# A change to a kernel

A Trainium2 kernel in raw Bass. Each change is traced through the code before it is run; then its result is given, and at the end why.

## The inputs

From the reference program:

~~~python
kernel_name = 'mk_gnn_ffn_d1_gnn_r8_9b7e7c'
~~~

The reference program's inputs, by name, type and shape:

~~~text
x: float32 [1250, 768]
src: int32 [21250]
dst: int32 [21250]
L0_gnn_W1: float32 [1024, 768]
L0_gnn_att_src1: float32 [8, 128]
L0_gnn_att_dst1: float32 [8, 128]
L0_gnn_b1: float32 [1024]
L0_gnn_W2: float32 [768, 1024]
L0_gnn_att_src2: float32 [1, 768]
L0_gnn_att_dst2: float32 [1, 768]
L0_gnn_b2: float32 [768]
L0_ffn_fc1_w: float32 [384, 768]
L0_ffn_fc1_b: float32 [384]
L0_ffn_fc2_w: float32 [768, 384]
L0_ffn_fc2_b: float32 [768]
L0_ffn_gate_pair: float32 [6, 2, 768]
L0_ffn_atom_in_w: float32 [5, 384, 768]
L0_ffn_atom_in_b: float32 [5, 384]
L0_ffn_atom_out_w: float32 [5, 768, 384]
L0_ffn_atom_out_b: float32 [5, 768]
L0_ffn_balance_bias: float32 [6, 2]
~~~

## The kernel

This version passes the check below. Parts that the changes do not touch are left out, as marked.

~~~python
from contextlib import ExitStack
import concourse.bass as bass
from concourse import mybir
F32 = mybir.dt.float32
F32R = mybir.dt.float32r
F16 = mybir.dt.float16
I32 = mybir.dt.int32
ACT = mybir.ActivationFunctionType
ALU = mybir.AluOpType
RMAX = bass.bass_isa.ReduceOp.max
N, D = 1250, 768
H, C = 8, 128
HC = H * C
FH = 384
NE = 21250
NP = 125
NT = N // NP
NG = NT // 2
GW = 2 * NP
# ... lines 20 to 30 left out
KD, KC, KF = D // 128, HC // 128, FH // 128
# ... lines 32 to 46 left out
PART = 0
# ... lines 48 to 57 left out
TURNED = 256
# ... lines 59 to 100 left out
def gnn_ffn_kernel(nc, x, src_cols, dst_cols, dst_rows, W1, W1T, as1T, ad1T, b1c, W2, W2T, as2T, ad2T,
# ... lines 102 to 107 left out
    ctx = ExitStack()
    with ctx:
        def sb(name, shape, dt=F32, where=ctx):
            return where.enter_context(nc.sbuf_tensor(name, shape, dt))
# ... lines 112 to 115 left out
        att1 = sb("att1", [C, 2, H])
        att2 = sb("att2", [128, 2, KD])
        attz = sb("attz", [C, H, 2 * H])
# ... lines 119 to 122 left out
        b1_sb = sb("b1_sb", [C, H])
# ... lines 124 to 128 left out
        w_ctx = ExitStack()
        w1n_sb = sb("w1n_sb", [C, H, D], F32, w_ctx)
        w_ctx.close()
        w_ctx = ExitStack()
        w2n_sb = sb("w2n_sb", [128, KD, HC], F32, w_ctx)
        w_ctx.close()
        w_ctx = ExitStack()
        atom_w = [sb(f"atom_w{i}", [128, KD * FH], F32, w_ctx) for i in range(2)]
        tok_ctx = ExitStack()
        gp = sb("gp", [NCLS, 2, D], F32, tok_ctx)
        tok_ctx.close()
        tok_ctx = ExitStack()
        bo = sb("bo", [NCLS, 2, D], F32, tok_ctx)
        tok_ctx.close()
        tok_ctx = ExitStack()
        cw = sb("cw", [NCLS, 2, D], F32, tok_ctx)
        tok_ctx.close()
        w_ctx.close()
        w_ctx = ExitStack()
        w2_sb = sb("w2_sb", [128, KC, D + 2], F32, w_ctx)
        w_ctx.close()
        w2_lo = sb("w2_lo", [128, KC, D + 2], F32R)
        two_ctx = ExitStack()
        h2_hi = sb("h2_hi", [NP, NT, D], F32R, two_ctx)
        x5 = sb("x5", [NP, D], F32, two_ctx)
        lo_ctx = ExitStack()
        h1Tt_lo = [sb(f"h1Tt_lo{p}", [C, H, NP], F32R, lo_ctx) for p in range(2)]
        rdT = [sb(f"rdT{p}", [C, H, NP], F32, lo_ctx) for p in range(2)]
        lo_ctx.close()
        atom_w.append(sb("atom_w2", [128, KD * FH], F32, two_ctx))
        whole = ExitStack()
        gT = sb("gT", [128, KF, GW], F32, whole)
        whole.close()
        gT_lo = sb("gT_lo", [128, KF, GW], F32R, two_ctx)
        tok_x = sb("tok_x", [NCLS, D], F32, two_ctx)
        tokT = sb("tokT", [128, KD, TOK], F32, two_ctx)
        two_ctx.close()
        early = ExitStack()
# ... lines 167 to 196 left out
        early.close()
        LC = sb("LC", [NP, NT, N])
        p1 = ExitStack()
# ... lines 200 to 204 left out
        hotr = [sb(f"hotr{w}", [CE, TRIP, GW, 2], F16, p1) for w in range(SUB)]
        LCw = [sb(f"LCw{p}", [NP, SUB * GW], F32, p1) for p in range(2)]
# ... lines 207 to 214 left out
        whole = ExitStack()
        w1_sb = sb("w1_sb", [128, KD, WH], F32, whole)
        whole.close()
# ... lines 218 to 220 left out
        whole = ExitStack()
        xT = [sb(f"xT{p}", [128, KD, NP], F32, whole) for p in range(2)]
        whole.close()
        xT_lo = [sb(f"xT_lo{p}", [128, KD, NP], F32R, p1) for p in range(2)]
        xT_first = sb("xT_first", [128, KD, NP], F32, p1)
        h1st = [sb(f"h1st{p}", [NP, HC], F32, p1) for p in range(2)]
        rows1 = sb("rows1", [H, 2, N], F32, p1)
        early_exp = sb("early_exp", [NP, 1], F32, p1)
        tile_rows = [sb(f"tile_rows{p}", [2 * H, NP], F32, p1) for p in range(2)]
        cols = [sb(f"cols{p}", [NP, 2 * H], F32, p1) for p in range(2)]
        p1.close()
# ... lines 232 to 237 stand in the diff
        nm = [sb(f"nm{q}", [NP, NT], F32, p3) for q in range(2)]
        den = [sb(f"den{q}", [NP, NT], F32, p3) for q in range(2)]
        dn = [sb(f"dn{q}", [NP, NT], F32, p3) for q in range(2)]
# ... lines 241 to 254 stand in the diff
        wrow2 = sb("wrow2", [2, HC], F32, once)
        once.close()
        hT = sb("hT", [C, H, N], F32, p3)
        p3.close()
        p4 = ExitStack()
        w2_ctx = ExitStack()
        w2_hi = sb("w2_hi", [128, KC, D + 2], F32R, w2_ctx)
        w2_ctx.close()
        x2 = [sb(f"x2_{j}", [NP, D], F32, p4) for j in range(2)]
        fc1_sb = sb("fc1_sb", [128, KD, FH], F32, p4)
        whole = ExitStack()
        fc2_sb = sb("fc2_sb", [128, KF, D], F32, whole)
        whole.close()
        fc2_lo = sb("fc2_lo", [128, KF, D], F32R, p4)
        pad5 = sb("pad5", [128, 16], F32, p4)
        hi_ctx = ExitStack()
        h1Tt_hi = [sb(f"h1Tt_hi{p}", [C, H, NP], F32R, hi_ctx) for p in range(2)]
        hi_ctx.close()
# ... lines 273 to 301 left out
        PT5_hi = sb("PT5_hi", [NP, NT, GW], F32R, p4)
        PT5_lo = sb("PT5_lo", [NP, NT, GW], F32R, p4)
# ... lines 304 to 306 left out
        gT_hi = sb("gT_hi", [128, KF, GW], F32R, p4)
        p4.close()
# ... lines 309 to 338 left out
        nadh_done, stt_done, max_done, nm_ready = (sem(n) for n in ("nadh_done", "stt_done", "max_done", "nm_ready"))
        exp_done, tb_full, tb_evac, agg_done = (sem(n) for n in ("exp_done", "tb_full", "tb_evac", "agg_done"))
        dn_done, rden_ready, rden_turned, rden_rows = (
            sem(n) for n in ("dn_done", "rden_ready", "rden_turned", "rden_rows"))
        agg_out, rden_stored, scaled, relu_done = (sem(n) for n in ("agg_out", "rden_stored", "scaled", "relu_done"))
# ... lines 344 to 364 left out
        hi_done, lo_done, tile_lo_done = sem("hi_done"), sem("lo_done"), sem("tile_lo_done")
        w1_hi_done, w1_lo_done, xT_lo_done = sem("w1_hi_done"), sem("w1_lo_done"), sem("xT_lo_done")
        raw_moved, lower_moved = sem("raw_moved"), [sem(f"lower_moved{p}") for p in range(2)]
        features_high, features_lower, lower_done = sem("features_high"), sem("features_lower"), sem("lower_done")
# ... lines 369 to 371 left out
        def _(sp):
# ... lines 373 to 413 left out
            def load_features(q, h):
                for a, b in ROWS:
                    sp.dma_start(h1s[q][a:b, :, :], h1_d[:, ds(h * C, C)].rearrange("(s p) c -> p s c", p=NP)[a:b, :, :]
# ... lines 417 to 434 left out
            for a, b in ROWS:
                sp.dma_start(h1s[0][a:b, 0:8, :], h1_d[0:FIRST, 0:C].rearrange("(s p) c -> p s c", p=NP)[a:b, :, :]
                             ).then_inc(head_first, 16)
            sp.wait_ge(h1_stored[0], TWO * NG)
            for a, b in ROWS:
                sp.dma_start(h1s[0][a:b, 8, :], h1_d[FIRST:FIRST + NP, 0:C][a:b, :]).then_inc(head_first, 16)
# ... lines 441 to 460 left out
            with sp.Fori(0, H // 2 - 1) as hh:
                for q in range(2):
                    if q == 1:
                        store_odd_first(hh)
                    sp.wait_ge(stt_done, NT * (2 * hh + q) + NT)
                    load_logits(q, 2 * hh + q + 2, 0)
                    (store_even, store_odd_last)[q](hh)
                    for b in range(1, 3):
                        sp.wait_ge(stt_done, NT * (2 * hh + q) + (NT + 2 * b))
                        load_logits(q, 2 * hh + q + 2, b)
                    sp.wait_ge(agg_done, NG * (2 * hh + q) + NG)
                    load_features(q, 2 * hh + q + 2)
                    sp.wait_ge(stt_done, NT * (2 * hh + q) + (NT + 6))
                    load_logits(q, 2 * hh + q + 2, 3)
                    sp.wait_ge(wattp, 3)
                    sp.wait_ge(stt_done, NT * (2 * hh + q) + (NT + 8))
                    load_w2(2 * hh + q)
# ... lines 478 to 483 stand in the diff
            sp.wait_ge(stt_done, NT * (H - 1))
            load_w2(H - 2)
            store_even(H // 2 - 1)
            sp.wait_ge(stt_done, NT * (H - 1) + 4)
            load_w2(H - 1)
            store_odd_first(H // 2 - 1)
            sp.wait_ge(rden_stored, 16 * (3 * H // 2 - 1))
# ... lines 491 to 561 left out
            for a, b in ROWS:
                sp.dma_start(out[N - GW + a:N - GW + b, :], x2f[0][a:b, :]).then_inc(out_stored[0], 16)
# ... lines 564 to 572 left out
        def _(pool):
# ... lines 574 to 592 left out
            def scale_by_sums(t):
                p = t % 2
                pool.wait_ge(sq_ready, t)
                pool.tensor_scalar(var[p][:, :], mv[p][:, 1:2], 1.0 / D, LN_EPS, ALU.mult, ALU.add).then_inc(rstd_ready, 1)
# ... lines 597 to 617 left out
            def add_bias(n):
                pool.wait_ge(x5_in, TWO * (n + 1))
                pool.tensor_tensor(x5[:, :], x5[:, :], b2_sb[0:NP, :], ALU.add).then_inc(xb_done, 1)
            def start_out(n):
# ... lines 622 to 624 left out
                pool.tensor_tensor(x2f[j][:, :], x2[j][:, :], fc2b_sb[0:NP, :], ALU.add).then_inc(x2f_done[j], 1)
            def after_x2(n):
                i, j = n // 2, n % 2
                pool.wait_ge(x2_done[j], i + 1)
                if n + 1 < NT:
                    load_x5(n + 1)
                pool.wait_ge(ln_step, 3 * n + 3)
                pool.tensor_tensor(rstd5[j][:, :], var5[j][:, :], powers[:, 0:1], ALU.pow).then_inc(rstd5_ready, 1)
                pool.wait_ge(y_ready, n + 1)
                if n > 0:
                    start_out(n - 1)
                if n + 1 < NT:
# ... lines 637 to 648 stand in the diff
            with pool.Fori(1, H // 2) as hh:
                for kk in range(2 * NG):
                    lower_by_sum(hh, kk)
            pool.wait_ge(agg_done, NG * H)
            pool.wait_ge(agg_out, NG * H)
            pool.memset(pick[:, :, :, :], 0.0).then_inc(pick_zero, 1)
            load_x5(0)
            pool.wait_ge(bias_in, 16 * 4)
# ... lines 657 to 665 left out
        def _(act):
# ... lines 667 to 669 left out
            act.activation(rstd[:, NT - 1:NT], tiny[:, :], ACT.Ln, bias=tiny[:, 0:1], scale=2.0)
# ... lines 671 to 674 left out
            act.dma_start(w1n_sb[:, :, :], W1.rearrange("(h c) d -> c h d", c=C)).then_inc(w1n_in, 16)
            def normalise(t):
# ... lines 677 to 679 left out
                act.activation(xn[p][:, :], xin[p][:, :], ACT.Identity, bias=nmr[p][:, 0:1],
                               scale=rstd[:, t:t + 1]).then_inc(xn_ready, 1)
            def first_turned():
                act.wait_ge(xt_full, 1)
                act.copy(xT_first[:, 0:4, :], bank[3][:, 0:4 * NP].rearrange("p (k n) -> p k n", k=4))
                act.copy(xT_first[:, 4:6, :], bank[4][:, 0:2 * NP].rearrange("p (k n) -> p k n", k=2)
                         ).then_inc(xT_ready, 1)
            def rows_turned(t):
# ... lines 688 to 691 left out
                act.copy(xT[p][:, 0:4, :], bank[3][:, 0:4 * NP].rearrange("p (k n) -> p k n", k=4))
                act.copy(xT[p][:, 4:6, :], bank[4][:, 0:2 * NP].rearrange("p (k n) -> p k n", k=2))
                act.copy(xT_hi[p][:, 0:4, :], bank[3][:, 0:4 * NP].rearrange("p (k n) -> p k n", k=4))
                act.copy(xT_hi[p][:, 4:6, :], bank[4][:, 0:2 * NP].rearrange("p (k n) -> p k n", k=2)
                         ).then_inc(xT_ready, 1)
            def log_counts(t):
                act.wait_ge(cnt_full, t + 1)
                freed(act, lc_stored[t % 2], TWO * (t // 2))
                for b in range(3):
                    c0, c1 = b * 2 * GW, min((b + 1) * 2 * GW, SUB * GW)
                    last = act.activation(LCw[t % 2][:, c0:c1], bank[b][0:NP, 0:c1 - c0], ACT.Ln,
                                          bias=tiny[:, 0:1], scale=2.0)
                last.then_inc(ln_done, 1)
            def features_out(t):
# ... lines 706 to 708 left out
                scale = 1.0
                if t in CENTRED:
                    act.wait_ge(rstd_ready, 2 * t + 1)
                    scale = rstd[:, t:t + 1]
                if t == NT - 1:
                    act.activation(h1s[0][:, t, :], bank[pieces[0][0]][0:NP, 0:C], ACT.Copy, scale=1.0
                                   ).then_inc(head_in[0], TWO)
                for b, c0, c1 in pieces:
                    c1 = min(c1, HC)
                    c = act.activation(h1st[t % 2][:, c0:c1], bank[b][0:NP, 0:c1 - c0], ACT.Copy, scale=scale)
                    if c0 != pieces[-1][1]:
                        c.then_inc(h1_piece, 1)
                if 0 < t < FUSED:
                    freed(act, rows_full, t - 1)
                    freed(act, col_done, t - 1)
                    c = act.activation(cols[t % 2][:, :], bank[5][0:NP, LOGIT0:LOGIT0 + 2 * H], ACT.Copy, scale=scale)
                c.then_inc(h1_out, 1)
            def centre_first():
                act.wait_ge(stat_step, 3)
                act.activation(xn[0][:, :], xin[0][:, :], ACT.Identity, bias=nmr[0][:, 0:1], scale=1.0).then_inc(xn_ready, 1)
            def means(t):
# ... lines 730 to 733 left out
                act.activation(xn[p][:, :], xin[p][:, :], ACT.Identity, bias=0.0, scale=1.0,
                               accum_out=mv[p][:, 0:1]).then_inc(mean_step, 1)
                act.wait_ge(mean_step, 2 * t - 1)
                act.activation(stats[p][:, 0, 0:1], mv[p][:, 0:1], ACT.Copy, scale=-1.0 / D).then_inc(mean_step, 1)
                act.wait_ge(mean_step, 2 * t)
            def centre(t):
                p = t % 2
                act.activation(xn[p][:, :], xin[p][:, :], ACT.Identity, bias=stats[p][:, 0, 0:1], scale=1.0
# ... lines 742 to 745 left out
            def squares(t):
                p = t % 2
                freed(act, rstd_ready, 2 * t - 4)
                act.activation(xn[p][:, :], xin[p][:, :], ACT.Square, bias=stats[p][:, 0, 0:1], scale=1.0,
# ... lines 750 to 760 left out
            for k in range(KD):
                act.wait_ge(w1_in[k // 2], 16)
                act.copy(w1_hi[:, k, 0:HC], w1_sb[:, k, 0:HC]).then_inc(w1_hi_done, 1)
# ... lines 764 to 776 left out
            for i in range(2, NT):
# ... lines 778 to 789 left out
                elif i + 2 < NT:
# ... lines 791 to 799 left out
            def exp(hh, k, first=False, last=False):
# ... lines 801 to 803 left out
                for j in range(2):
                    r, t = (2 * k + j) % 4, 2 * g + j
                    act.wait_ge(max_done, 2 * n + (j + 1))
                    e = act.activation(L[r][:, :], L[r][:, :], ACT.Exp, bias=nm[q][:, t:t + 1], scale=-1.0,
                                       accum_out=den[q][:, t:t + 1])
                e.then_inc(exp_done, 1)
            def evac(hh, k, first=False, last=False):
                lag = 1
                if (first and k < lag) or (last and k - lag >= 2 * NG):
                    return
                q, g, n, h = at(hh, k, lag)
                for b in range(5):
                    act.wait_ge(tb_full, NG * n + b + 1)
                    if b == 0 and not (first and k - lag < 2):
# ... lines 818 to 826 stand in the diff
                                 turned[0:NP, 0:2 * GW].rearrange("p (s n) -> p s n", s=2)).then_inc(tb_evac, 1)
            def part_higher(hh, k, first=False, last=False):
                if last or k % NG or (first and k == 0):
# ... lines 830 to 837 stand in the diff
                    return
                m, h, q, t0, t1 = b
                act.wait_ge(rden_turned, m + 1)
                freed(act, rden_stored, 16 * m)
                act.copy(rrow[0:t1 - t0, 0:NP], bank[4][0:t1 - t0, 0:NP]).then_inc(rden_rows, 1)
            def sums_out(hh, k, first=False, last=False):
                lag = 3
                if (first and k < lag) or (last and k - lag >= 2 * NG):
# ... lines 846 to 852 left out
                act.copy(hT[:, ds(h, 1), g * GW:(g + 1) * GW].rearrange("c h n -> c (h n)"),
                         bank[2 + (k - lag) % 2][:, 0:GW]).then_inc(agg_out, 1)
# ... lines 855 to 877 left out
            act.wait_ge(stt_done, NT * H)
            def w2_higher(ks):
                for k in ks:
                    act.copy(w2_hi[:, k, :], w2_sb[:, k, :]).then_inc(hi_done, 1)
            def finish(p, i):
                act.wait_ge(scaled, 2 * i + (p + 1))
                for h in range(H):
                    part = hT[:, h:h + 1, ds((2 * i + p) * NP, NP)].rearrange("c h n -> c (h n)")
                    r = act.activation(part, part, ACT.Relu, bias=b1_sb[:, h:h + 1], scale=1.0)
                r.then_inc(relu_done, 1)
            def tile_of_hT(p, i):
# ... lines 889 to 891 left out
                act.copy(h1Tt_hi[p][:, :, :], hT[:, :, ds((2 * i + p) * NP, NP)]).then_inc(tile_ready, 1)
            def h2_out(p, i):
                act.wait_ge(h2_full, 2 * i + (p + 1))
                for b in range(2):
                    c = act.copy(h2_hi[:, ds(2 * i + p, 1), b * HALF:(b + 1) * HALF].rearrange("p t n -> p (t n)"),
# ... lines 897 to 915 left out
            def slope_5(n):
# ... lines 917 to 921 left out
                act.activation(L5[j][:, :], as2[:, :], ACT.Identity, bias=nad2[:, n:n + 1], scale=SLOPE
                               ).then_inc(slope5, 1)
            def exp_5(n):
                j = n % 2
                act.wait_ge(nm_ready, n + 1)
                act.activation(L5[j][:, :], L5[j][:, :], ACT.Exp, bias=nm5[:, j:j + 1], scale=1.0,
                               accum_out=den5[:, j:j + 1]).then_inc(exp_done, 1)
            def evac_5(i, first=False):
                for b in range(5):
# ... lines 931 to 933 left out
                    act.copy(PT5_hi[:, 2 * b:2 * b + 2, :],
                             bank[T5BANK[i][b]][0:NP, 0:2 * GW].rearrange("p (s n) -> p s n", s=2)).then_inc(tb_evac, 1)
            def ffn_5(i, tokens=False):
                for c in range(3):
                    act.wait_ge(y_full, 3 * i + c + 1)
                    act.copy(yT[:, 2 * c:2 * c + 2, :, :], bank[YBANK[c]][:, 0:2 * GW]
                             .rearrange("p (k j n) -> p k j n", k=2, j=2)).then_inc(y_evac, 1)
                if tokens:
                    act.wait_ge(y_evac, 3)
                    act.copy(tokT[:, :, :], yT[:, :, 0, 0:TOK]).then_inc(tokT_done, 1)
                def gelu(to, m):
                    return act.activation(to[:, m, :], bank[6 + m // 2][:, (m % 2) * GW:(m % 2 + 1) * GW], ACT.Gelu,
                                          bias=fc1b_sb[:, m:m + 1], scale=1.0)
# ... lines 947 to 954 left out
            def ffn_last(j):
                columns = slice(j * NP, (j + 1) * NP)
                for c, (k0, k1) in enumerate(((0, 4), (4, KD))):
                    act.wait_ge(y_full, 3 * (NG - 1) + 2 * j + c + 1)
                    act.copy(yT[:, k0:k1, j, :], bank[LAST_YBANK[j][c]][:, 0:(k1 - k0) * NP]
                             .rearrange("p (k n) -> p k n", k=k1 - k0)).then_inc(y_evac, 1)
                act.wait_ge(ffn_full, 2 * (NG - 1) + (j - 1))
                for m in range(KF):
# ... lines 963 to 965 left out
                    for to in (gT_hi, gT):
                        g = act.activation(to[:, m, columns], bank[LAST_UP[j][m]][:, at0:at0 + NP], ACT.Gelu,
                                           bias=fc1b_sb[:, m:m + 1], scale=1.0)
                        if j == 1 or m == KF - 1:
                            g.then_inc(gelu_done if to is gT_hi else gelu_kept, 1)
            def split_fc2():
                act.wait_ge(ffn_in, 32)
                for m in range(KF):
                    act.copy(fc2_hi[:, m, :], fc2_sb[:, m, :]).then_inc(hi_done, 1)
            def units_out(part):
                for c in range(0, len(UNITS[part]), 4):
                    rows, at0 = TOK * min(4, len(UNITS[part]) - c), c // 4 * PIECE
                    last = act.copy(pre[0:rows, at0:at0 + PIECE], bank[7][0:rows, UNIT0 + at0:UNIT0 + at0 + PIECE])
                last.then_inc(pre_done, 1)
            def hidden_of_atoms(part):
                act.wait_ge(units_turned, part + 1)
                for c, u in enumerate(UNITS[part]):
                    at0 = TOK * (c % 4)
                    g = act.activation(hid[:, u, :], bank[c // 4][:, at0:at0 + NCLS], ACT.Gelu,
                                       bias=atom_b[:, u:u + 1], scale=1.0)
# ... lines 986 to 1031 left out
        def _(pe):
# ... lines 1033 to 1053 left out
            def count_edges(t, plan_of_t):
# ... lines 1055 to 1062 left out
                with pe.Fori(0, count) as c:
                    for w in range(SUB):
                        out = bank[w // 2][0:NP, (w % 2) * GW:(w % 2 + 1) * GW]
# ... lines 1066 to 1118 left out
            def products(t, parts=(0, 1, 2), pieces=None, count=None):
# ... lines 1120 to 1124 left out
                for part, (rows, weights) in enumerate(((xT_hi, w1_hi), (xT_hi, w1_lo), (xT_lo, w1_hi))):
# ... lines 1126 to 1129 left out
                    for b, c0, c1 in pieces or (THIRDS if t < FUSED else LAST_HALVES if t == NT - 1 else HALVES):
                        if part == 0 and b == 6:
                            pe.wait_ge(h1_piece, 2 * t - 1)
                        elif part == 0 and b == 4:
                            pe.wait_ge(row1_out, 2)
                        elif part == 0 and b == 7 and t < NT - 1:
                            pe.wait_ge(h1_piece, 2 * t)
                        elif part == 0:
# ... lines 1138 to 1217 left out
            def turn_bank(hh, k, b, first=False, last=False):
# ... lines 1219 to 1226 left out
                if first and k - lag in (1, 2):
                    if turned_bank(first, k - lag, b) == 7:
                        pe.wait_ge(h1_out, NT)
                    elif last_in(k - lag, b):
                        pe.wait_ge(tb_evac, NG * (n - 1) + last_in(k - lag, b))
                elif b == 0 and not (first and k == lag):
                    pe.wait_ge(tb_evac, NG * n)
                if b == PART // 2 and not (first and k - lag <= NG):
# ... lines 1235 to 1243 left out
            def aggregate(hh, k, first=False, last=False):
# ... lines 1245 to 1249 left out
                pe.wait_ge(tb_evac, NG * n + NG)
                if first and k == lag:
                    pe.wait_ge(head_first, 2 * TWO)
                elif g == 0:
                    pe.wait_ge(head_in[q], TWO * (hh + 1))
                if not (first and k - lag < 2):
                    pe.wait_ge(agg_out, n + -1)
                sums = bank[2 + p][:, 0:GW]
                plain = first and k - lag < NG
# ... lines 1259 to 1276 stand in the diff
                if b is None:
                    return
                m, h, q, t0, t1 = b
                pe.wait_ge(rden_ready, m + 1)
                if not (first and k == NG):
                    pe.wait_ge(rden_rows, m)
                if first and k == NG + LATE // 2:
# ... lines 1284 to 1316 left out
            pe.wait_ge(tb_evac, NG * NG * H)
# ... lines 1318 to 1350 left out
            for k in range(KC):
                mm = pe.matmul(bank[6][0:NP, 0:GW], watt2[:, k, 0:1].to_broadcast([128, NP]), hT[:, k, N - GW:N],
# ... lines 1353 to 1358 left out
            def turn_5(i, b):
# ... lines 1360 to 1363 left out
                elif b >= 3:
                    pe.wait_ge(t5_evac, 5 * i + (b - 2))
                elif b == 2:
                    pe.wait_ge(x2_done[0], i)
                elif i > 1:
# ... lines 1369 to 1387 left out
            def add_5(i, j, b, term, sources):
                rows, features = TERMS[term]
                for s in sources:
                    if j == 0 and b == 0 and s % 2 == 0 and term != "hl":
                        if term == "hh":
                            pe.wait_ge(tb_evac, TURNED_BANKS + 5 * i + s // 2 + 1)
# ... lines 1394 to 1428 left out
            def turn_y(i):
                pe.wait_ge(y_ready, 2 * i + 2)
                for c in range(3):
                    if c == 2:
                        freed(pe, out_done[1], i)
                    elif i < NG - 1:
                        pe.wait_ge(t5_evac, 5 * i + (9 + c))
                    elif c == 0:
# ... lines 1437 to 1458 left out
            def ffn_up(i, part=None):
# ... lines 1460 to 1463 left out
                for m in range(KF):
                    for k in range(KD):
                        mm = pe.matmul(bank[6 + m // 2][:, (m % 2) * GW:(m % 2 + 1) * GW],
# ... lines 1467 to 1520 left out
            def ffn_down_last():
                terms = ((gT_hi, fc2_hi, gelu_done, 2 * (NG - 1) + 1), (gT_hi, fc2_lo, None, 0),
                         (gT_lo, fc2_hi, gelu_lower, NG))
                for ms in ((0, 1), (2,)):
                    for b in range(2):
                        for part, (rows, weights, made, before) in enumerate(terms):
                            for m in ms:
                                if made is not None and b == 0:
                                    pe.wait_ge(made, before + m + 1)
                                mm = pe.matmul(bank[down_bank(NG - 1, 1) + b][0:NP, 0:HALF], rows[:, m, NP:GW],
# ... lines 1531 to 1575 left out
        def _(dve):
            def first_statistics():
# ... lines 1578 to 1586 left out
                dve.tensor_scalar(var[0][:, :], mv[0][:, 1:2], LN_EPS, None, ALU.add).then_inc(stat_step, 1)
# ... lines 1588 to 1594 left out
            for j in range(2):
                s = dve.tensor_scalar(a2[:, j, :], tlo[:, :], float(WD - 1), cmin[:, j:j + 1], ALU.add, ALU.is_ge)
# ... lines 1597 to 1616 left out
            dve.tensor_scalar(qa[:, :], srcf[:, :], 1.0 / GW, 0.5 / GW - 0.5, ALU.mult, ALU.add).then_inc(edge_step, 1)
            dve.wait_ge(edge_step, 2)
            dve.tensor_scalar(qb[:, :], qa[:, :], 1.5 * 2.0 ** 23, None, ALU.add).then_inc(edge_step, 1)
            dve.wait_ge(edge_step, 3)
            dve.tensor_scalar(qc[:, :], qb[:, :], -1.5 * 2.0 ** 23, None, ALU.add).then_inc(edge_step, 1)
# ... lines 1622 to 1626 left out
            dve.scalar_tensor_tensor(r16[:, 0:NCH], qc[:, :], -float(GW), srcf[:, :], ALU.mult, ALU.add
                                     ).then_inc(edge_step, 1)
            dve.scalar_tensor_tensor(gcol[:, 0:NCH], dstf[:, :], float(SUB), qc[:, :], ALU.mult, ALU.add
# ... lines 1630 to 1641 left out
            then(dve.tensor_tensor(off[0][:, :, :], nf[:, :, :], wide(st), ALU.subtract))
            then(dve.tensor_scalar(flat(off[1]), flat(off[0]), 15.0, None, ALU.min))
            then(dve.tensor_tensor(sw[:, :, :], off[1][:, :, :], wide(st), ALU.add))
            then(dve.tensor_tensor(flat(need[0]), last, flat(sw), ALU.subtract))
            then(dve.tensor_scalar(flat(need[1]), flat(need[0]), 1.0 / VISIT, (VISIT // 2 - NCH) / VISIT, ALU.mult, ALU.add))
            then(dve.tensor_scalar(flat(need[2]), flat(need[1]), 1.5 * 2.0 ** 23, None, ALU.add))
            then(dve.tensor_scalar(flat(need[3]), flat(need[2]), -1.5 * 2.0 ** 23, 1.0, ALU.add, ALU.max))
            then(dve.tensor_reduce(run[0][:, 9:19], need[3][:, :, :], mybir.AxisListType.X, ALU.max))
            for i, shift in enumerate((1, 2, 4, 8)):
                then(dve.tensor_tensor(run[i + 1][:, 8:18], run[i][:, 8:18], run[i][:, 8 - shift:18 - shift], ALU.add))
            then(dve.scalar_tensor_tensor(trip[:, :], run[4][:, 8:18], 64.0, run[0][:, 9:19], ALU.mult, ALU.add))
            then(dve.scalar_tensor_tensor(trip2[:, :], st[:, :], 2.0 ** 15, trip[:, :], ALU.mult, ALU.add))
# ... lines 1654 to 1656 left out
            dve.tensor_scalar(packed[:, NT:2 * NT], trip2[:, :], NCH * 2.0 ** 15, None, ALU.add)
            then(dve.tensor_reduce(packed[:, 0:NT], offw[:, :, :], mybir.AxisListType.X, ALU.add))
            dve.tensor_copy(plan[:, :], packed[:, :]).then_inc(plan_ready, 1)
            def local_rows(t):
                dve.tensor_scalar(g16[t % 2][:, :], gcol[:, :], -float(t * SUB * NP), None, ALU.add).then_inc(g16_set, 1)
# ... lines 1662 to 1665 left out
            def one_hots(t, aways, trips):
# ... lines 1667 to 1670 left out
                with dve.Fori(0, count) as c:
                    for w in range(SUB):
# ... lines 1673 to 1675 left out
                        dve.tensor_tensor(hotr[w][:, :, :, :],
                                          iota2[:, 0:GW, :].unsqueeze(1).to_broadcast([CE, TRIP, GW, 2]),
                                          r16[:, ds(2 * pair, 2 * TRIP)].rearrange("p (q j) -> p q j", j=2)
                                          .unsqueeze(2).to_broadcast([CE, TRIP, GW, 2]), ALU.is_equal)
# ... lines 1680 to 1700 left out
            def rows_of(t):
                dve.wait_ge(rows_full, t + 1)
                turned = bank[4][0:H, TURNED:TURNED + NP]
                dve.tensor_copy(rows1[:, 0, t * NP:(t + 1) * NP], turned)
                dve.tensor_scalar(rows1[:, 1, t * NP:(t + 1) * NP], turned, SLOPE, None, ALU.mult).then_inc(rows_out, 1)
# ... lines 1706 to 1717 left out
            def rows_lower(t):
                p = t % 2
                dve.wait_ge(xT_ready, t + 1)
                dve.tensor_tensor(xT_lo[p][:, :, :], xT[p][:, :, :], xT_hi[p][:, :, :].bitcast(F32), ALU.subtract
# ... lines 1722 to 1759 left out
            for k in range(KD):
# ... lines 1761 to 1765 left out
                dve.tensor_tensor(w1_lo[:, k, 0:HC], w1_sb[:, k, 0:HC], w1_hi[:, k, 0:HC].bitcast(F32),
                                  ALU.subtract).then_inc(w1_lo_done, 1)
# ... lines 1768 to 1773 left out
            turned = bank[5][:, 256:256 + 2 * H * KD].rearrange("p (k c) -> p k c", k=KD)
            dve.tensor_copy(watt1[:, :, :], turned)
            dve.tensor_copy(w1_hi[:, :, HC:WH], turned).then_inc(watt_done, 1)
            dve.wait_ge(watt_done, 2)
            dve.tensor_tensor(w1_lo[:, :, HC:WH], turned, w1_hi[:, :, HC:WH].bitcast(F32), ALU.subtract
# ... lines 1779 to 1822 left out
            def reciprocals(hh, k, first=False, last=False):
# ... lines 1824 to 1828 left out
                dve.tensor_scalar(dn[q][:, t0:t1], den[q][:, t0:t1], EPS, None, ALU.add).then_inc(dn_done, 1)
                dve.wait_ge(dn_done, m + 1)
                dve.reciprocal(rden[q][:, t0:t1], dn[q][:, t0:t1]).then_inc(rden_ready, 1)
            def logits(hh, k, first=False, last=False):
# ... lines 1833 to 1843 left out
                for j in range(2):
# ... lines 1845 to 1847 left out
                    elif k == 1:
                        dve.wait_ge(lc_stored[0], TWO * NG)
                    dve.scalar_tensor_tensor(L[r][:, :], asb[q][0:NP, 1, :], nadh[q][:, t:t + 1], asb[q][0:NP, 0, :],
                                             ALU.add, ALU.max).then_inc(stt_done, 1)
                reciprocals(hh, k, first=first)
                for j in range(2):
                    r, t = (2 * k + j) % 4, 2 * g + j
                    dve.wait_ge(stt_done, 2 * n + (j + 1))
# ... lines 1856 to 1858 left out
                    dve.tensor_tensor_reduce(out=L[r][:, :], in0=L[r][:, :], in1=LC[:, t, :], scale=-1.0,
                                             scalar=-FLOOR, op0=ALU.add, op1=ALU.min,
                                             accum_out=nm[q][:, t:t + 1]).then_inc(max_done, 1)
            def lower_part(hh, k, first=False, last=False):
                lag = 1
                if (first and k - lag < NG) or (last and k - lag >= 2 * NG):
                    return
                q, g, n, h = at(hh, k, lag)
# ... lines 1867 to 1873 stand in the diff
                    dve.wait_ge(agg_done, n + -1)
                dve.tensor_tensor(PT_lo[p][:, :], bank[turned_bank(first, k - lag, PART // 2)][0:NP, 0:GW],
                                  PT_hi[p][:, 0, :].bitcast(F32), ALU.subtract).then_inc(lower_done, 1)
            def step(hh, k, **at_end):
                logits(hh, k, **at_end)
                if at_end.get("first") and k == 6:
                    wrow2_out()
                if at_end.get("first") and k == 7:
# ... lines 1882 to 1891 left out
            def w2_lower(ks):
                for k in ks:
                    dve.wait_ge(hi_done, k + 1)
                    dve.tensor_tensor(w2_lo[:, k, :], w2_sb[:, k, :], w2_hi[:, k, :].bitcast(F32), ALU.subtract
                                      ).then_inc(lo_done, 1)
            def scale(p, i):
# ... lines 1898 to 1903 left out
                by = rdA if isinstance(i, int) and i == 0 else rdT
                dve.tensor_tensor(part, part, by[p][:, :, :], ALU.mult).then_inc(scaled, 1)
            def finish(p):
                dve.wait_ge(scaled, p + 1)
                for h in range(H):
                    part = hT[:, h, p * NP:(p + 1) * NP]
                    r = dve.tensor_scalar(part, part, b1_sb[:, h:h + 1], 0.0, ALU.add, ALU.max)
# ... lines 1911 to 1914 left out
            for p in range(2):
                scale(p, 0)
# ... lines 1917 to 1920 left out
            def h2_out(p, i):
# ... lines 1922 to 1926 left out
                for b in range(2):
                    c = slice(b * HALF, (b + 1) * HALF)
                    s = dve.tensor_tensor(h2_lo[:, ds(t, 1), c].rearrange("p t n -> p (t n)"), bank[2 * p + b][0:NP, 0:HALF],
                                          h2_hi[:, ds(t, 1), c].rearrange("p t n -> p (t n)").bitcast(F32), ALU.subtract)
# ... lines 1931 to 1936 left out
            def tile_lower(p, i):
                dve.wait_ge(tile_ready, 2 * i + (p + 1))
                dve.tensor_tensor(h1Tt_lo[p][:, :, :], hT[:, :, ds((2 * i + p) * NP, NP)],
                                  h1Tt_hi[p][:, :, :].bitcast(F32), ALU.subtract).then_inc(tile_lo_done, 1)
            tile_lower(0, 0)
            tile_lower(1, 0)
            scale(0, 1)
            h2_out(0, 0)
            tile_lower(0, 1)
            scale(1, 1)
# ... lines 1947 to 1949 left out
            with dve.Fori(1, NG - 1) as i:
                scale(0, i + 1)
# ... lines 1952 to 1954 left out
                scale(1, i + 1)
# ... lines 1956 to 1958 left out
            row_of(bank[6], NT - 2, N - GW, GW)
            row_of(bank[5], NT - 1, N - GW - NP, NP)
            def lower_5(i):
                for b in range(5):
                    dve.wait_ge(tb_evac, TURNED_BANKS + 5 * i + b + 1)
                    dve.tensor_tensor(PT5_lo[:, 2 * b:2 * b + 2, :],
                                      bank[T5BANK[i][b]][0:NP, 0:2 * GW].rearrange("p (s n) -> p s n", s=2),
                                      PT5_hi[:, 2 * b:2 * b + 2, :].bitcast(F32), ALU.subtract).then_inc(t5_evac, 1)
            def reciprocals_5(i):
                dve.wait_ge(exp_done, NG * H + 2 * i + 2)
                dve.tensor_scalar(dn5[:, :], den5[:, :], EPS, None, ALU.add).then_inc(dn_done, 1)
                dve.wait_ge(dn_done, BATCHES + i + 1)
                dve.reciprocal(rden5[:, :], dn5[:, :]).then_inc(rden_ready, 1)
            def mask_5(n):
                j = n % 2
                dve.wait_ge(slope5, n + 1)
                dve.tensor_tensor(L5[j][:, :], L5[j][:, :], as2[:, :], ALU.max).then_inc(stt_done, 1)
                dve.wait_ge(stt_done, NT * H + n + 1)
                dve.wait_ge(lct_in, TWO * (n + 1))
                alone(dve)
                dve.tensor_tensor_reduce(out=L5[j][:, :], in0=L5[j][:, :], in1=LCt[:, :], scale=1.0,
                                         scalar=-3e38, op0=ALU.add, op1=ALU.max,
# ... lines 1981 to 1983 left out
            def norm_5(i, j, first=False):
# ... lines 1985 to 1990 left out
                for b in range(2):
                    c = slice(b * HALF, (b + 1) * HALF)
                    s = dve.scalar_tensor_tensor(x2[j][:, c], bank[2 + 2 * j + b][0:NP, 0:HALF], rden5[:, j:j + 1],
                                                 x5[:, c], ALU.mult, ALU.add)
# ... lines 1995 to 2003 left out
                dve.tensor_scalar(var5[j][:, :], mv5[j][:, 1:2], LN_EPS, None, ALU.add).then_inc(ln_step, 1)
# ... lines 2005 to 2007 left out
                dve.tensor_scalar(y5[j][:, :], x2[j][:, :], mv5[j][:, 0:1], rstd5[j][:, 0:1],
                                  ALU.subtract, ALU.mult).then_inc(y_ready, 1)
            def lower_gelu(i):
                dve.wait_ge(gelu_done, 2 * i + 1)
                dve.tensor_tensor(gT_lo[:, 0:2, :], gT[:, 0:2, :], gT_hi[:, 0:2, :].bitcast(F32), ALU.subtract)
                dve.wait_ge(gelu_kept, i + 1)
                dve.tensor_tensor(gT_lo[:, 2, :], gT[:, 2, :], gT_hi[:, 2, :].bitcast(F32), ALU.subtract
                                  ).then_inc(gelu_lower, 1)
            def lower_last(j):
                columns = slice(j * NP, (j + 1) * NP)
                for ms in (((0, 1, 2),), ((0,), (1,), (2,)))[j]:
                    dve.wait_ge(gelu_kept, NG + (0, ms[0] + 1)[j])
                    part = slice(ms[0], ms[-1] + 1)
                    dve.tensor_tensor(gT_lo[:, part, columns], gT[:, part, columns], gT_hi[:, part, columns].bitcast(F32),
                                      ALU.subtract).then_inc(gelu_lower, 1)
            def lower_fc2():
                for m in range(KF):
                    dve.wait_ge(hi_done, KC + m + 1)
                    dve.tensor_tensor(fc2_lo[:, m, :], fc2_sb[:, m, :], fc2_hi[:, m, :].bitcast(F32), ALU.subtract
                                      ).then_inc(lo_done, 1)
            def out_5(i, j):
                dve.wait_ge(ffn_full, 2 * i + (j + 1))
                dve.wait_ge(x2f_done[j], i + 1)
                for b in range(2):
# ... lines 2032 to 2034 left out
                    s = dve.tensor_tensor(x2f[j][:, c], bank[down_bank(i, j) + b][0:NP, 0:HALF], x2f[j][:, c], ALU.add)
# ... lines 2036 to 2045 left out
            def gate_logits():
# ... lines 2047 to 2049 left out
                for in0, in1, to in ((y, y, sq[:, 0:1]), (gp[:, 0, :], gp[:, 0, :], sq[:, 1:2]),
                                     (gp[:, 1, :], gp[:, 1, :], sq[:, 2:3]),
                                     (y, gp[:, 0, :], dots[:, 0:1]), (y, gp[:, 1, :], dots[:, 1:2])):
                    link(dve.tensor_tensor_reduce(out=x2f[1][0:NCLS, :], in0=in0, in1=in1, scale=1.0, scalar=0.0,
                                                  op0=ALU.mult, op1=ALU.add, accum_out=to))
# ... lines 2055 to 2059 left out
                link(dve.tensor_tensor(lg[0][:, :], lg[2][:, :], bal[:, :], ALU.add))
                link(dve.tensor_reduce(g1[0][:, :], lg[0][:, :], mybir.AxisListType.X, ALU.max))
                link(dve.tensor_scalar(lg[1][:, :], lg[0][:, :], g1[0][:, 0:1], None, ALU.subtract))
            def gate_weights():
                dve.wait_ge(gate_exp, 1)
                link(dve.tensor_reduce(g1[1][:, :], lg[2][:, :], mybir.AxisListType.X, ALU.add))
# ... lines 2066 to 2068 left out
                link(dve.tensor_scalar(g1[4][:, :], g1[3][:, :], -1.0, 1.0, ALU.mult, ALU.add))
# ... lines 2070 to 2072 left out
                for r, weight in ((0, g1[0]), (1, g1[5])):
                    link(dve.scalar_tensor_tensor(tok_x[:, :], bo[:, r, :], weight[:, 0:1], tok_x[:, :], ALU.mult, ALU.add))
# ... lines 2075 to 2081 left out
            def add_route(r, used, weight):
# ... lines 2083 to 2087 left out
                return dve.scalar_tensor_tensor(tok_x[:, :], cw[:, r, :], weight[:, 0:1], tok_x[:, :],
                                                ALU.mult, ALU.add)
# ... lines 2090 to 2187 left out
~~~

## The check

Each version is built for the chip and then run in the instruction-level simulator with its race detector on. The run must end, and the outputs must be finite and agree with the reference within bounds. A version can fail by a data race, a semaphore race, a deadlock, NaN or inf, wrong values, a read of memory that it has not written, or a refusal by the build. The simulator fills memory that was never written with NaN and refuses most reads of bytes that still belong to an earlier tile.

## Change 1, to the kernel above

~~~diff
--- before.py
+++ after.py
@@ -232,6 +232,9 @@
         p3 = ExitStack()
         asb = [sb("asb0", [128, 2, N], F32, p3), None]
         L = [sb(f"L{r}", [NP, N], F32, p3) for r in range(4)]
+        once = ExitStack()
+        rdA = [sb(f"rdA{p}", [C, H, NP], F32, once) for p in range(2)]
+        once.close()
         asb[1] = sb("asb1", [128, 2, N], F32, p3)
         nadh = [sb(f"nadh{q}", [NP, NT], F32, p3) for q in range(2)]
         pad_mx = sb("pad_mx", [NP, 2 * 16], F32, p3)
@@ -241,14 +244,13 @@
         rden = [sb(f"rden{q}", [NP, NT], F32, p3) for q in range(2)]
         h1s = [sb(f"h1s{q}", [NP, NT, C], F32, p3) for q in range(2)]
         rrow = sb("rrow", [NT, NP + 3], F32, p3)
-        rdA = [sb(f"rdA{p}", [C, H, NP], F32, p3) for p in range(2)]
-        h1p_hi = [sb(f"h1p_hi{q}", [NP, 2, C], F32R, p3) for q in range(2)]
-        h1p_lo = [sb(f"h1p_lo{q}", [NP, 2, C], F32R, p3) for q in range(2)]
-        h1p_neg = [sb(f"h1p_neg{q}", [NP, C], F32R, p3) for q in range(2)]
-        PT_hi = [sb(f"PT_hi{p}", [NP, 2, GW], F32R, p3) for p in range(2)]
+        h1p_hi = [sb(f"h1p_hi{q}", [NP, 3, C], F32R, p3) for q in range(2)]
+        h1p_lo = [sb(f"h1p_lo{q}", [NP, 3, C], F32R, p3) for q in range(2)]
+        h1p_neg = [sb(f"h1p_neg{q}", [NP, 2, C], F32R, p3) for q in range(2)]
+        PT_hi = [sb(f"PT_hi{p}", [NP, 3, GW], F32R, p3) for p in range(2)]
         PT_lo = [sb(f"PT_lo{p}", [NP, GW], F32R, p3) for p in range(2)]
-        PT_neg = [sb(f"PT_neg{p}", [NP, GW], F32R, p3) for p in range(2)]
-        pad3 = sb("pad3", [128, 640], F32, p3)
+        PT_sum = [sb(f"PT_sum{p}", [NP, 2, GW], F32R, p3) for p in range(2)]
+        pad3 = sb("pad3", [128, 872], F32, p3)
         PT = [sb(f"PT{s}", [NP, NT, GW], F32, p3) for s in range(2)]
         once = ExitStack()
         sb("pad_hT", [C, (H - 1) * N], F32, once)
@@ -478,6 +480,8 @@
             def load_reciprocals(t):
                 if t >= 4:
                     sp.wait_ge(scaled, t - 1)
+                if t < 2:
+                    sp.wait_ge(stt_done, NT * H)
                 to = (rdA if t < 2 else rdT)[t % 2]
                 sp.dma_start(to[:, :, :], rden_d.rearrange("(a h) n -> a h n", a=1)[:, :, t * NP:(t + 1) * NP]
                              .to_broadcast([C, H, NP])).then_inc(rd_first if t < 2 else rd_in[t % 2], 16)
@@ -637,12 +641,12 @@
                     add_bias(n + 1)
             def lower_by_sum(hh, kk):
                 n, p = 2 * NG * hh + kk, kk % 2
-                pool.wait_ge(tb_evac, NG * n + (PART // 2 + 1))
+                pool.wait_ge(tb_evac, NG * n + 2)
                 alone(pool)
-                pool.dma_start(PT_neg[p][:, :].bitcast(F32), PT[p][:, PART + 1, :]).then_inc(raw_moved, 16)
+                pool.dma_start(PT_sum[p][:, :, :].bitcast(F32), PT[p][:, 1:3, :]).then_inc(raw_moved, 16)
                 pool.wait_ge(raw_moved, 16 * n + (16 - 16 * NG))
                 alone(pool)
-                pool.dma_start(PT_neg[p][:, :].bitcast(F32), PT_hi[p][:, 1, :].bitcast(F32), accum_op=ALU.add
+                pool.dma_start(PT_sum[p][:, :, :].bitcast(F32), PT_hi[p][:, 1:3, :].bitcast(F32), accum_op=ALU.add
                                ).then_inc(lower_moved[p], 16)
             for kk in range(NG, 2 * NG):
                 lower_by_sum(0, kk)
@@ -818,9 +822,14 @@
                         act.wait_ge(agg_done, n + -1)
                     turned = bank[turned_bank(first, k - lag, b)]
                     if b == PART // 2 and not (first and k - lag < NG):
-                        act.copy(PT_hi[(k - lag) % 2][:, :, :],
+                        act.copy(PT_hi[(k - lag) % 2][:, 0:2, :],
                                  turned[0:NP, 0:2 * GW].rearrange("p (s n) -> p s n", s=2))
-                        act.activation(PT[(k - lag) % 2][:, PART + 1, :], turned[0:NP, GW:2 * GW], ACT.Copy, scale=-1.0
+                        act.activation(PT[(k - lag) % 2][:, 1, :], turned[0:NP, GW:2 * GW], ACT.Copy, scale=-1.0
+                                       ).then_inc(tb_evac, 1)
+                    elif b == 1 and not (first and k - lag < NG):
+                        act.copy(PT[(k - lag) % 2][:, 2:4, :],
+                                 turned[0:NP, 0:2 * GW].rearrange("p (s n) -> p s n", s=2))
+                        act.activation(PT_hi[(k - lag) % 2][:, 2, :], turned[0:NP, 0:GW], ACT.Copy, scale=-1.0
                                        ).then_inc(tb_evac, 1)
                     else:
                         act.copy(PT[(k - lag) % 2][:, 2 * b:2 * b + 2, :],
@@ -830,8 +839,8 @@
                     return
                 q, g, n, h = at(hh, k, 0)
                 act.wait_ge(head_in[q], TWO * (hh + 1))
-                act.activation(h1p_neg[q][:, :], h1s[q][:, PART + 1, :], ACT.Copy, scale=-1.0)
-                act.copy(h1p_hi[q][:, :, :], h1s[q][:, PART:PART + 2, :]).then_inc(features_high, 1)
+                act.activation(h1p_neg[q][:, :, :], h1s[q][:, 1:3, :], ACT.Copy, scale=-1.0)
+                act.copy(h1p_hi[q][:, :, :], h1s[q][:, 0:3, :]).then_inc(features_high, 1)
             def rows_out_of(hh, k, first=False, last=False):
                 b = batch(hh, k, first)
                 if b is None:
@@ -1259,18 +1268,20 @@
                 for s in range(NT):
                     if first and k == lag and s == 8:
                         pe.wait_ge(head_in[q], TWO * (hh + 1))
-                    if plain or s not in (PART, PART + 1):
-                        mm = pe.matmul(sums, h1s[q][:, s, :], PT[p][:, s, :], start=(s == (0 if plain else PART + 2)), stop=(plain and s == NT - 1))
+                    if plain or s > 2:
+                        mm = pe.matmul(sums, h1s[q][:, s, :], PT[p][:, s, :], start=(s == (0 if plain else 3)), stop=(plain and s == NT - 1))
                 if not plain:
                     if g == 0:
                         pe.wait_ge(features_lower, h)
                     pe.wait_ge(lower_done, n + (1 - NG))
-                    for s in range(2):
-                        pe.matmul(sums, h1p_hi[q][:, s, :], PT_hi[p][:, s, :], start=False, stop=False)
+                    for s in range(3):
+                        high = h1p_neg[q][:, 1, :] if s == 2 else h1p_hi[q][:, s, :]
+                        pe.matmul(sums, high, PT_hi[p][:, s, :], start=False, stop=False)
                         pe.matmul(sums, h1p_lo[q][:, s, :], PT_hi[p][:, s, :], start=False, stop=False)
                     pe.matmul(sums, h1p_hi[q][:, 0, :], PT_lo[p][:, :], start=False, stop=False)
                     pe.wait_ge(lower_moved[p], 16 * NG * hh + 16 * ((k - lag) // 2 - (NG // 2 - p)))
-                    mm = pe.matmul(sums, h1p_neg[q][:, :], PT_neg[p][:, :], start=False, stop=True)
+                    pe.matmul(sums, h1p_neg[q][:, 0, :], PT_sum[p][:, 0, :], start=False, stop=False)
+                    mm = pe.matmul(sums, h1p_hi[q][:, 2, :], PT_sum[p][:, 1, :], start=False, stop=True)
                 mm.then_inc(agg_done, 1)
             def turn_reciprocals(hh, k, first=False, last=False):
                 b = batch(hh, k, first)
@@ -1867,7 +1878,9 @@
                 p = (k - lag) % 2
                 if g == 0:
                     dve.wait_ge(features_high, h)
-                    dve.tensor_tensor(h1p_lo[q][:, :, :], h1s[q][:, PART:PART + 2, :], h1p_hi[q][:, :, :].bitcast(F32),
+                    dve.tensor_tensor(h1p_lo[q][:, 0:2, :], h1s[q][:, 0:2, :], h1p_hi[q][:, 0:2, :].bitcast(F32),
+                                      ALU.subtract)
+                    dve.tensor_tensor(h1p_lo[q][:, 2, :], h1p_hi[q][:, 2, :].bitcast(F32), h1s[q][:, 2, :],
                                       ALU.subtract).then_inc(features_lower, 1)
                 dve.wait_ge(tb_evac, NG * n + (PART // 2 + 1))
                 if not (first and k - lag < NG + 2):
~~~

### Trace

1. Hunks in order.
 - Allocation: `rdA` moves into a closed `once` stack between `L` and `asb[1]`.
 - Allocation: `h1p_hi`/`h1p_lo` grow to 3 rows, `h1p_neg` to 2, `PT_hi` to 3. `PT_neg` becomes `PT_sum` with 2 rows, and `pad3` goes from 640 to 872.
 - SP: `load_reciprocals(t)` for t < 2 gains `sp.wait_ge(stt_done, NT * H)`.
 - Pool: `lower_by_sum` waits for `NG * n + 2` and moves rows 1:3.
 - ACT evac: bank b = 0 keeps its form, and b = 1 gains a branch writing `PT` rows 2:4 and `PT_hi` row 2.
 - ACT `part_higher`: rows 1:3 negated, rows 0:3 rounded.
 - PE `aggregate`: plain products only for s > 2, three split slices, two products with `PT_sum`.
 - DVE `lower_part`: two subtractions into `h1p_lo`.

2. Space in bytes per partition. Removed from the tail: `rdA`, 2·8·125·4 = 8000. Added: `h1p_hi` 1024, `h1p_lo` 1024, `h1p_neg` 1024, `PT_hi` 2·1000 = 2000, `PT_sum` over `PT_neg` 2000, `pad3` 232·4 = 928. The sum is 8000, so `PT` and `hT` keep their addresses but for rounding. If each tensor were rounded to 32 bytes, the new sum would be 32 smaller, so space cannot run out. `asb1` is 2·1250·4 = 10000 bytes and covers all 8000 of `rdA`.

3. Does loading `rdA` overwrite logits still in use? The printed reader of `asb[1]` is `dve.scalar_tensor_tensor(L[r]..., asb[q]...)`, which carries `stt_done`. Ten tiles times eight heads give 80 = `NT * H`, the new wait. The last `load_logits(1, ...)` is at hh = 2 and serves head 7, whose loads must land before head 7's reads; that DVE wait is left out. `stt_done` passes 80 only in `mask_5`, after all of these. Nothing printed reads `asb[1]` afterwards.

4. Can the new SP wait block? Head 7's logits and features come from the SP loop before this point, and `load_w2(H - 1)` precedes it. ACT's row copy for batch m = 11 needs `rden_stored` 176, which SP itself already waits for with `16 * (3 * H // 2 - 1)` = 176. No printed path to the 80th increment needs a later SP instruction. The call lines of `load_reciprocals` are left out. The chain stays open upwards only, so no cycle is visible.

5. Who writes the new `rdA` bytes in the fourth phase? Relative to the base of `p3`, `asb0` ends at 10000 and `L` at about 30000, so `rdA0` is about 30000..34000 and `rdA1` about 34000..38000. In `p4`, `w2_hi` is 8·770·4 = 24640 bytes from 0. `x2` takes 6144, `fc1_sb` 9216, `fc2_lo` 9216 and `pad5` 64, again ending at 24640. `h1Tt_hi0` is 24640..28640 and `h1Tt_hi1` 28640..32640, which meets `rdA0`.
 Is that a race? `h1Tt_hi[1]` is first written by `tile_of_hT(1, 0)`, which copies tile 1 of `hT` after its relu. The DVE relu `finish(1)` begins with `dve.wait_ge(scaled, p + 1)`, that is 2, so both scales reading `rdA` have completed. The ACT-side wait is in left-out lines, but it must order against that relu already for `hT` itself. `w2_hi`, written after `stt_done` 80, stops at 24640. The addresses in lines 273 to 301, and that of `pick`, which Pool clears after `agg_done` 40, are not printed; nothing can be claimed of them.

6. Evac counts. Group n adds five to `tb_evac`, one per bank. Branch b = 1 increments only on its last instruction, so the count stays 5n + b + 1. For n = 5 Pool waits for 27, meaning b = 0 and b = 1 are evacuated. For n = 79 it waits for 397 of 400. The bank for b = 1 holds s = 2 in columns 0:250 and s = 3 in 250:500, so `PT[2:4]` and `-turned[0:GW]` for `PT_hi` row 2 take the right halves. In both b = 0 and b = 1 ACT's earlier write precedes the incrementing one in a strict FIFO. Output goes to SBUF from PSUM, legal for ACT.

7. Values of the sums. `PT[1]` = −P1 and `PT_hi[1]` = hi(P1), so `PT_sum[0]` = −lo(P1). `PT[2]` = P2 and `PT_hi[2]` = −hi(P2), so `PT_sum[1]` = lo(P2). Both DMAs have equal shapes [125, 2, 250] and no repeated destination. The accumulate runs from Pool, the engine the Trainium skill's DMA page requires, and it follows a completion wait: n = 5 gives 80 + 16 − 80 = 16, and n = 6 gives 32.

8. Values of the products. `h1p_neg` = (−h1, −h2) and `h1p_lo[2]` = hi(h2) − h2 = −lo(h2).
 - s = 0: hi·hi, lo·hi and `h1p_hi[0]`·`PT_lo`: unchanged.
 - s = 1: hi·hi, lo·hi, and (−h1)(−lo P1): positive.
 - s = 2: (−hi h2)(−hi P2), (−lo h2)(−hi P2), hi(h2)·lo(P2): all positive, with only lo·lo dropped.
 Non-plain groups run s = 3..9 plainly with `start` at s = 3, so slices 0 to 2 are not counted twice. The plain groups of head 0 still use s = 0..9 and now reach `PT[2:4]` through the old `else` branch, as `first and k - lag < NG` keeps them out. The last product has `stop=True`.

9. Reuse of buffers, p = n % 2. Group n = 7 rewrites what group 5 used. ACT at b = 0 waits `agg_done` ≥ n − 1 = 6, so group 5's products are complete, and those had waited for `lower_moved[1]` ≥ 16, which closes both DMA reads. The b = 1 writes come later in ACT order. Pool's overwrite of `PT_sum[1]` waits for `tb_evac` 37, itself behind that ACT wait. For k − lag = 5, 6, 8 the `lower_moved` waits are 16 (p = 1), 16 (p = 0), 32 (p = 0), agreeing with one increment of 16 per group.

10. Feature buffers. `h1p_*[q]` for head h is written after `head_in[q]`; SP reloads `h1s[q]` only after `agg_done` reaches the end of head h − 2, so older PE reads are over. `h1p_neg` is written before the `features_high` increment on the same FIFO. DVE waits for that, then writes `h1p_lo` rows 0:2 and row 2, incrementing on the second. Could the first still be in flight? The Trainium skill's VectorE page has each op wait for the pipe to empty before a dependent completes as a start gap, and warns only about a later DVE read without a semaphore; here PE reads after the later instruction's increment, and the two writes are disjoint. ACT/DVE queues are strict FIFO.

11. PSUM: bank b = 1 is read only by ACT; PE's later rewrite goes by `tb_evac`, incremented by ACT's last read. DVE still reads only the b = 0 bank, under `lower_done`. No new pair meets on a bank in the printed lines.

12. Weighing: signs, counts and shapes agree, the region sizes balance but for rounding, and every rewritten buffer has a wait. The riskiest new access is the load of `rdA` over `asb[1]`, closed for the logits by `sp.wait_ge(stt_done, NT * H)` and for `h1Tt_hi[1]` by `dve.wait_ge(scaled, p + 1)`. What remains is an early writer in unprinted `p4` allocations, which would show as a data race. The forecast is a pass.

Verdict before the run: it passes the check (chance of passing: 77 in 100).

### Result

The version passed the check. It also gave the right result on a Trainium2 chip.

## Why change 1 passed

A near version failed with a data race:

~~~text
RaceCondition: Single-core race (core 0)
WRITE(w2_hi) without proper synchronization with prior op READ(rdA1) which is DVE instruction #573, but this WRITE is only synchronized with DVE instructions through #572.
Prior Instruction I-10117 : DVE TensorTensor wait:S[agg_out]>=36 out=[dt.float32@hT_set+125:[[10000, 128], [1250, 8], [1, 125]]] in=[dt.float32@hT_set+125:[[10000, 128], [1250, 8], [1, 125]], dt.float32@rdA1_set:[[1000, 128], [1, 1000]]] op=AluOpType.mult  update:S[scaled]++1
Current Instruction I-1893 : ACT TensorCopy out=[dt.float32r@w2_hi_set+770:[[6160, 128], [1, 770]]] in=[dt.float32@w2_sb_set+770:[[6160, 128], [1, 770]]]  update:S[hi_done]++1
~~~

From that version to this one:

~~~diff
--- before.py
+++ after.py
@@ -231,9 +231,9 @@
         p1.close()
         p3 = ExitStack()
+        asb = [sb("asb0", [128, 2, N], F32, p3), None]
+        L = [sb(f"L{r}", [NP, N], F32, p3) for r in range(4)]
         once = ExitStack()
         rdA = [sb(f"rdA{p}", [C, H, NP], F32, once) for p in range(2)]
         once.close()
-        asb = [sb("asb0", [128, 2, N], F32, p3), None]
-        L = [sb(f"L{r}", [NP, N], F32, p3) for r in range(4)]
         asb[1] = sb("asb1", [128, 2, N], F32, p3)
         nadh = [sb(f"nadh{q}", [NP, NT], F32, p3) for q in range(2)]
@@ -482,5 +482,5 @@
                     sp.wait_ge(scaled, t - 1)
                 if t < 2:
-                    sp.wait_ge(stt_done, NT * (H - 1))
+                    sp.wait_ge(stt_done, NT * H)
                 to = (rdA if t < 2 else rdT)[t % 2]
                 sp.dma_start(to[:, :, :], rden_d.rearrange("(a h) n -> a h n", a=1)[:, :, t * NP:(t + 1) * NP]
~~~

The place most likely to break was the new home of `rdA`. Counted from the base of `p3`, `asb0` takes 10000 bytes and the four `L` tiles 20000. `rdA0` is therefore about 30000..34000 and `rdA1` about 34000..38000, under `asb[1]`. In `p4`, `w2_hi` is 8·770·4 = 24640 bytes from the same base, so the two never meet.

The near version allocated `rdA` before `asb0`, at 0..8000. Its message names `w2_hi_set+770`, the k = 1 copy. That is bytes 3080..6160, against `rdA1` at 4000..8000. ACT's write was not ordered after DVE #573, the `scaled` multiply of tile 1. Moving the allocation below `L` removes the overlap. The rule comes from the message: a write needs an order after a prior read of the same bytes.

The wait moved with it. `asb[0]` serves head 6, so 70 increments sufficed there. `asb[1]` serves head 7, whose last logits read brings `stt_done` to `NT * H` = 80. That wait protects the logits and would not have ordered `w2_hi`. Keeping 70 with the new placement was not run.

The other new reads are covered: `pool.wait_ge(tb_evac, NG * n + 2)` puts the evacuation of banks 0 and 1 before the move of `PT` rows 1:3. The signs of the `PT_sum` and `h1p_neg` products cancel.

The trace in hindsight. Step 5 decided it: it placed `rdA` at about 30000 and ended `w2_hi` at 24640. Step 12 then named the `asb[1]` load as riskiest, while the near run broke at `w2_hi`.

Step 6 is false in "For n = 79 it waits for 397 of 400": there are 5·8 = 40 groups, so the last is n = 39, waiting for 197 of 200.

Step 10 is false in "warns only about a later DVE read without a semaphore": the VectorE page also names a ScalarE accumulator case and a hang between unwaited Vector instructions.

Steps 3, 4 and 5 left open DVE's wait for head 7's load, the `load_reciprocals` calls, the ACT wait before `h1Tt_hi[1]` and the unprinted `p4` tensors. The pass settles these for the simulated run.

To carry over. When a buffer moves into memory shared across phases, lay out the byte ranges of every phase that reuses that base, then check both the previous reader's last count and the next writer's order against the buffer's last read.
